# A change to a kernel

A Trainium2 kernel in Tile. Each change is traced through the code before it is run; then its result is given, and at the end why.

## The inputs

From the reference program:

~~~python
kernel_name = 'mk_conv_seq_d2_conv_nchw512_ba0c9a'
def setup_inputs(seed: int = 0):
    np.random.seed(seed)
    _w = jnp.asarray
    def _rec_inputs():
        import jax
        import jax.numpy as jnp
        _gk = jax.random.key(seed)
        x = -0.0003929 + 0.9999 * jax.random.normal(jax.random.fold_in(_gk, 1), (8, 512, 64, 64), jnp.float32)
        return x
    x = _rec_inputs()
    def _L0_conv_setup():
        import jax, jax.numpy as jnp
        import numpy as np
        B, C, H, W = (8, 512, 64, 64)
        K = 8
        def conv1x1(x, w, b):
            return jnp.einsum('bchw,oc->bohw', x, w) + b[None, :, None, None]
        def maxpool2x2(x):
            b, c, h, w = x.shape
            return x.reshape(b, c, h // 2, 2, w // 2, 2).max(axis=(3, 5))
        key = jax.random.key(seed)
        ks = jax.random.split(key, 9)
        Cqk, Cv = (C // K, C // 2)
        sc = lambda fan_in: 1.0 / np.sqrt(fan_in)
        return {'x': jax.random.normal(ks[0], (B, C, H, W), jnp.float32), 'Wf': jax.random.normal(ks[1], (Cqk, C), jnp.float32) * sc(C), 'bf': jnp.zeros((Cqk,), jnp.float32), 'Wg': jax.random.normal(ks[2], (Cqk, C), jnp.float32) * sc(C), 'bg': jnp.zeros((Cqk,), jnp.float32), 'Wh': jax.random.normal(ks[3], (Cv, C), jnp.float32) * sc(C), 'bh': jnp.zeros((Cv,), jnp.float32), 'Wv': jax.random.normal(ks[4], (C, Cv), jnp.float32) * sc(Cv), 'bv': jnp.zeros((C,), jnp.float32), 'gamma': jnp.float32(0.5)}
    _L0_conv_all = _L0_conv_setup()
    _L0_conv_in = {k: v for k, v in _L0_conv_all.items() if k in ('Wf', 'bf', 'Wg', 'bg', 'Wh', 'bh', 'Wv', 'bv', 'gamma', )}
    del _L0_conv_all
    def _L1_conv_setup():
        import jax, jax.numpy as jnp
        import numpy as np
        PARAM = 10.0
        EPS = 1e-10
        def delu(x):
            return PARAM * jax.nn.relu(x) + jnp.exp(PARAM * jnp.minimum(x, 0.0))
        key = jax.random.key(seed)
        ks = jax.random.split(key, 8)
        B, C, H, W = (8, 512, 64, 64)
        d = C // 8
        x = jax.random.normal(ks[0], (B, C, H, W), dtype=jnp.float32)
        wq = jax.random.normal(ks[1], (d, C), dtype=jnp.float32) * 0.02
        bq = jnp.zeros((d,), dtype=jnp.float32)
        wk = jax.random.normal(ks[2], (d, C), dtype=jnp.float32) * 0.02
        bk = jnp.zeros((d,), dtype=jnp.float32)
        wv = jax.random.normal(ks[3], (C, C), dtype=jnp.float32) * 0.02
        bv = jnp.zeros((C,), dtype=jnp.float32)
        gamma = jnp.zeros((1,), dtype=jnp.float32) + 0.5
        return {'x': x, 'wq': wq, 'bq': bq, 'wk': wk, 'bk': bk, 'wv': wv, 'bv': bv, 'gamma': gamma}
    _L1_conv_all = _L1_conv_setup()
    _L1_conv_in = {k: v for k, v in _L1_conv_all.items() if k in ('wq', 'bq', 'wk', 'bk', 'wv', 'bv', 'gamma', )}
    del _L1_conv_all
    return {
        "x": x,
        "L0_conv_Wf": _L0_conv_in["Wf"],
        "L0_conv_bf": _L0_conv_in["bf"],
        "L0_conv_Wg": _L0_conv_in["Wg"],
        "L0_conv_bg": _L0_conv_in["bg"],
        "L0_conv_Wh": _L0_conv_in["Wh"],
        "L0_conv_bh": _L0_conv_in["bh"],
        "L0_conv_Wv": _L0_conv_in["Wv"],
        "L0_conv_bv": _L0_conv_in["bv"],
        "L0_conv_gamma": _L0_conv_in["gamma"],
        "L1_conv_wq": _L1_conv_in["wq"],
        "L1_conv_bq": _L1_conv_in["bq"],
        "L1_conv_wk": _L1_conv_in["wk"],
        "L1_conv_bk": _L1_conv_in["bk"],
        "L1_conv_wv": _L1_conv_in["wv"],
        "L1_conv_bv": _L1_conv_in["bv"],
        "L1_conv_gamma": _L1_conv_in["gamma"],
    }
~~~

## The kernel

This version passes the check below. Parts that the changes do not touch are left out, as marked.

~~~python
from contextlib import ExitStack
import concourse.bass as bass
import concourse.tile as tile
from concourse import mybir
from concourse._compat import with_exitstack
from concourse.masks import make_identity
F32 = mybir.dt.float32
U16 = mybir.dt.uint16
AF = mybir.ActivationFunctionType
ALU = mybir.AluOpType
AX = mybir.AxisListType
PARAM = 10.0
EPS = 1e-10
P = 128
QP = 32
CH = 512
# ... lines 17 to 39 left out
):
    nc = tc.nc
    B, C, H, W = x.shape
    N = H * W
    D = WfT.shape[1]
    CV = WhT.shape[1]
    KT = C // P
    VT = CV // P
    NCHUNK = N // CH
    M = N // 4
    MT = M // P
    NT = CH // P
    TOTAL = B * NCHUNK
    HN = CH // 2
# ... lines 54 to 78 left out
    def winograd_weights(name, a11, a12, a21, a22, shape):
        t = const.tile([P, 4] + shape, F32, name=name)
        s1, s2, s3, s4 = (t[:, i] for i in range(4))
# ... lines 82 to 122 left out
    w_v7, form_w_v7 = winograd_weights(
        "w_v7", *(w_v[:, j, bass.ts(i, C // 2)] for i in range(2) for j in range(2)), [C // 2]
# ... lines 125 to 139 left out
    def prepare_late(i):
        if i == 0:
            nc.gpsimd.tensor_scalar(w_v, w_v, g0, None, ALU.mult)
        elif i < 5:
# ... lines 144 to 151 left out
    def run(ctx, general):
        xa = ctx.enter_context(tc.tile_pool(name="xa", bufs=1))
        xb = ctx.enter_context(tc.tile_pool(name="xb", bufs=1))
        yc = ctx.enter_context(tc.tile_pool(name="yc", bufs=2))
        image = ctx.enter_context(tc.tile_pool(name="image", bufs=2))
        qpool = ctx.enter_context(tc.tile_pool(name="qpool", bufs=5))
        work1 = ctx.enter_context(tc.tile_pool(name="work1", bufs=1))
        work = ctx.enter_context(tc.tile_pool(name="work", bufs=2))
        temp = ctx.enter_context(tc.tile_pool(name="temp", bufs=7))
        turned = ctx.enter_context(tc.tile_pool(name="turned", bufs=1))
        small = ctx.enter_context(tc.tile_pool(name="small", bufs=4))
# ... lines 163 to 176 stand in the diff
            w_fg = work1.tile([P, VT, CH], F32, tag="o", name="w_fg").rearrange("p v n -> p (v n)")
            w_fg = w_fg[:, 0:CH].rearrange("p (k n) -> p k n", k=KT)
            nc.scalar.dma_start(out=w_fg[:, :, 0:D], in_=WfT.rearrange("(k p) o -> p k o", p=P))
            nc.scalar.dma_start(out=w_fg[:, :, D : 2 * D], in_=WgT.rearrange("(k p) o -> p k o", p=P))
            w_h = work1.tile([P, 2, CH], F32, tag="r", name="w_h").rearrange("p i n -> p (i n)")
# ... lines 182 to 186 left out
        def blocks(name, tag):
            return work1.tile([P, 4, HN], F32, tag=tag, name=name)
        LEAD = NCHUNK + 1
        x_a, x_b = {}, {}
        def load_a(a):
            b, j = divmod(a, NCHUNK)
            if a == LEAD - 2:
                x_a[a] = xb.tile([P, KT, CH], F32, tag="xb", name=f"xa_{a}")
            elif a < LEAD - 2 and a % 3 < 2:
                if a == 0:
                    x_a["early"] = work1.tile([P, 2, KT, CH], F32, tag="E", name="x_early")
# ... lines 198 to 200 left out
            if a == 0:
                for k in range(KT):
                    nc.sync.dma_start(out=x_a[a][:, k, :], in_=xr[b, :, k, bass.ts(j, CH)])
            else:
                if a == 1 and not general:
                    nc.gpsimd.tensor_copy(x_a[a][0:1, 0, 0:1], w_fg[0:1, 0, 2 * D - 1 : 2 * D])
                nc.sync.dma_start(out=x_a[a], in_=xr[b, :, :, bass.ts(j, CH)])
        def waits(s):
            return TOTAL - NCHUNK <= s < TOTAL - 1
        def load_b(s):
# ... lines 211 to 214 left out
                x_b[s] = xb.tile([P, KT, CH], F32, tag="xb", name=f"xb_{s}")
            nc.sync.dma_start(out=x_b[s], in_=xr[b, :, :, bass.ts(j, CH)])
        st = {}
        fs, vps, spills = {}, {}, {}
        th, es, sums, totals, rq, rtots, te, os_, to = ({} for _ in range(9))
        pxs, x_last, stored, late = [], {}, {}, {}
# ... lines 221 to 227 left out
        def image_of(a):
            b, j = divmod(a, NCHUNK)
            if j == 0 and b not in st:
                st[b] = {
                    "g": image.tile([P, MT // 2, P], F32, tag="g", name=f"g_{b}"),
                    "vT": image.tile([P, MT, CV], F32, tag="vT", name=f"vT_{b}"),
                    "ks": image.tile([P, NCHUNK], F32, tag="ks", name=f"ks_{b}"),
# ... lines 235 to 266 left out
        def a_conv(a):
            b, j = divmod(a, NCHUNK)
            v, slots, chains, acc, todo = {}, {}, {}, {}, []
            def at(t, fn, *args):
                todo.append((t, fn, args))
# ... lines 272 to 287 left out
            s_early = a < LEAD - 1
            def sums(first, last):
# ... lines 290 to 301 left out
            def h(r, n):
                return acc["h"][:, n, r - 1, :]
            def into(to_, c, op):
                nc.vector.tensor_tensor(to_, to_, chains[c], op)
            def first_20():
                tag = "o" if s_early and a % 2 else "h"
                acc["h"] = work1.tile([P, 2, VT, HN], F32, tag=tag, name=f"h_{a}")
                nc.scalar.activation(h(2, 0), chains["A"], AF.Identity, bias=b_h[:, 1:2])
            def first_01():
                acc["fg"] = scratch(f"fg_{a}")[:, 0:HN]
                nc.scalar.copy(acc["fg"], chains["B"])
# ... lines 313 to 317 left out
            def last_01():
                nc.vector.scalar_tensor_tensor(
                    acc["fg"], chains["C"], b_fg, acc["fg"], ALU.add, ALU.subtract
                )
            def out_g():
                g = acc["fg"]
                up = slice(D, 2 * D)
                nc.vector.scalar_tensor_tensor(
                    g[up], chains["A"][up], b_fg[up], acc["fg"][up], ALU.add, ALU.max
# ... lines 327 to 331 left out
            def out_f():
                f = acc["f"] = scratch(f"fs_{a}")
                nc.scalar.activation(
                    parity(f[0:D], 0), rows_of(chains["A"][0:D]), AF.Identity, bias=b_fg[0:D]
                )
                nc.scalar.copy(parity(f[0:D], 1), rows_of(acc["fg"][0:D]))
                spills[a] = f
            def out_pool():
                vp = vps[a] = work1.tile([P, VT, P], F32, tag="vp", name=f"vp_{a}")
                m = scratch(f"hm_{a}").rearrange("p (v n) -> p v n", v=VT)
                nc.vector.tensor_tensor(m, acc["h"][:, 0], acc["h"][:, 1], ALU.max)
                m = m.rearrange("p v (n c) -> p c v n", c=2)
                nc.vector.tensor_tensor(vp, m[:, 0], m[:, 1], ALU.max)
            at(8.2, sums, 0, 4)
            at(8.21, sums, 4, 14)
            t_first = (24.0, 24.8, 27.5) if s_early else (17.9, 18.4, 20.5)
            for i, (t, ps) in enumerate((
                (t_first[0], (3, 8, 1, 14, 17) if s_early else (1, 3, 8, 14, 17)),
                (28.25 if s_early else 18.43, (4, 2) if s_early else (2, 4)), (23.4, (5, 7, 11)), (26.4, (6, 10)),
# ... lines 351 to 357 left out
            at(t_first[2], lambda: into(h(2, 1), "E", ALU.add))
            at(t_first[2] + (1.9 if s_early else 0.5), lambda: into(h(2, 1), "A", ALU.subtract))
            at(t_first[2] + (1.91 if s_early else 0.51), lambda: into(h(2, 1), "B", ALU.subtract))
            if s_early:
                zeroth[a] = todo[0]
                first = [todo[1]] + [x for x in todo if x[1] in (first_20, first_01, first_11_21)]
                first += [x for x in todo if x[1] is product and x[2][0] in (1, 3, 8, 14, 17, 2, 4)]
                first += todo[-3:]
                todo[:] = [x for x in todo if x not in first][1:]
                firsts[a] = sorted(first, key=lambda x: x[0])
# ... lines 368 to 375 stand in the diff
            at(31.7, lambda: into(h(2, 0), "D", ALU.add))
            at(31.8, out_g)
# ... lines 378 to 383 left out
        def load_f(n):
            f = work1.tile([P, CH], F32, tag="f", name=f"f_{n}")
# ... lines 386 to 388 left out
        def split_v(a):
            w = work1.tile([P, 2, CH], U16, tag="w0", name=f"wv_{a}").rearrange("p h n -> p (h n)")
            w = halves["v", a] = w[:, 0 : 2 * CV]
            w = w.rearrange("p (h v n) -> p h v n", h=2, v=VT)
            nc.scalar.copy(w, vps[a].bitcast(U16).rearrange("p v (n h) -> p h v n", h=2))
        def turn_v(a):
            u = work1.tile([P, 2 * NT, P], U16, tag="u0", name=f"uv_{a}")[:, 0 : 2 * VT, :]
            turned_halves["v", a] = u
            nc.sync.dma_start_transpose(out=u, in_=halves["v", a])
        def join_v(a):
            b, j = divmod(a, NCHUNK)
            v = st[b]["vT"][:, j, :].bitcast(U16).rearrange("p (v c h) -> p h v c", v=VT, h=2)
            nc.scalar.copy(v, turned_halves["v", a].rearrange("p (h v) c -> p h v c", h=2))
        def a_turn(a):
            b, j = divmod(a, NCHUNK)
            vT = bank(f"pvT_{a}")
            for v in range(VT):
                nc.tensor.transpose(vT[:, bass.ts(v, P)], vps[a][:, v, :], ident)
            nc.scalar.copy(st[b]["vT"][:, j, :], vT[:, 0:CV])
        def sums_of_v(b):
            hm = MT // 2
            a11, a12, a21, a22 = (
                st[b]["vT"][:, bass.ts(j, hm), bass.ts(i, P)] for i in range(2) for j in range(2)
            )
            s1, s2, s3, s4 = (
# ... lines 414 to 421 stand in the diff
            if "E" not in late:
                late["E"] = work1.tile([P, MT, CH], F32, tag="E", name="E")
            return late["E"]
        def weigh(s, i):
            g = st[s // NCHUNK]["g"]
            sc = [wide(f"s_{s}_{i}_{e}", 2 * i + e) for e in range(2)]
# ... lines 428 to 433 left out
        def weigh_general(s, t):
            g = st[s // NCHUNK]["g"]
            sc = [bank(f"s_{s}_{t}_{e}") for e in range(2)]
            for e in range(2):
                nc.tensor.matmul(
                    sc[e], fs[s][half(e), bass.ts(t, P)], g[half(e), :, :], start=True, stop=True
                )
            nmaxs = []
            for e in range(2):
                nmaxs.append(small.tile([P, 1], F32, tag="nmax", name=f"nmax_{s}_{t}_{e}"))
# ... lines 444 to 447 left out
            for e in range(2):
                p = scratch(f"p_{s}_{t}_{e}")
                nc.scalar.activation(p, sc[e], AF.Exp, bias=nmaxs[0])
                tr = bank(f"tr_{s}_{t}_{e}").rearrange("p (i n) -> p i n", n=P)
                for i in range(MT // 2):
                    nc.tensor.transpose(tr[:, i, :], p[:, bass.ts(i, P)], ident)
                for i in range(MT // 2):
                    nc.vector.tensor_copy(es[s][:, 2 * i + e, bass.ts(t, P)], tr[:, i, :])
# ... lines 456 to 458 left out
        def sum_of_e(s, m):
            if m == 2:
                r = sums[s] = work1.tile([P, 2, CH], F32, tag="r", name=f"r_{s}")
                nc.vector.tensor_tensor(r, es[s][:, 0:2, :], es[s][:, 2:4, :], ALU.add)
            elif m < MT:
                nc.vector.tensor_tensor(sums[s], sums[s], es[s][:, m : m + 2, :], ALU.add)
            else:
                r = sums[s]
                nc.vector.tensor_tensor(r[:, 0, :], r[:, 0, :], r[:, 1, :], ALU.add)
        def by_quarters(s):
# ... lines 469 to 478 stand in the diff
                    start=True, stop=True,
                )
        def invert(s):
# ... lines 482 to 488 stand in the diff
            nc.sync.dma_start(out=d, in_=rq[s][0:P:QP, :])
            u = rtots[s] = work1.tile([P, CH], F32, tag="rb", name=f"rb_{s}")
            nc.sync.dma_start(out=u, in_=d.rearrange("(o i) n -> o (i n)", o=1).to_broadcast([P, CH]))
        def spread_now(s):
            rtots[s] = bank(f"rtot_{s}")
            for i in range(NT):
                row = ident[:, i * QP : i * QP + 1].to_broadcast([P, P])
                nc.tensor.matmul(
                    rtots[s][:, bass.ts(i, P)], row, rq[s], start=True, stop=True
                )
        def look(s):
            pt = totals[s]
            nc.scalar.activation(pt, pt, AF.Copy, accum_out=chk[:, 0, s : s + 1])
            nc.scalar.activation(pt, rq[s], AF.Copy, accum_out=chk[:, 1, s : s + 1])
        def block(s, i, j):
            return es[s][:, bass.ts(i, MT // 2), bass.ts(j, HN)]
        def normalize_block(s, i, j):
            b = block(s, i, j)
            r = rtots[s][:, bass.ts(j, HN)].unsqueeze(1).to_broadcast([P, MT // 2, HN])
            nc.vector.tensor_tensor(b, b, r, ALU.mult)
        def sums_of_e(s, i):
            if i == 1:
                te[s] = {1: block(s, 0, 0), 2: block(s, 1, 0), 3: block(s, 1, 1)}
                te[s][5] = blocks(f"T1_{s}", "T1")
                nc.vector.tensor_tensor(te[s][5], block(s, 0, 1), block(s, 0, 0), ALU.subtract)
            elif i == 2:
                te[s][6] = blocks(f"T2_{s}", "T2")
                nc.vector.tensor_tensor(te[s][6], block(s, 1, 1), te[s][5], ALU.subtract)
            elif i == 3:
                te[s][7] = blocks(f"T3_{s}", "T3")
                nc.vector.tensor_tensor(te[s][7], block(s, 1, 1), block(s, 0, 1), ALU.subtract)
            else:
                te[s][4] = blocks(f"T4_{s}", "T4")
                nc.vector.tensor_tensor(te[s][4], te[s][6], block(s, 1, 0), ALU.subtract)
# ... lines 523 to 562 stand in the diff
                if i in outs:
                    at(t_out, outs[i])
        def project(s, at, t, t_store):
            m = {}
            def of_x(i, j):
                return x_b[s][:, 2 * i : 2 * i + 2, bass.ts(j, HN)]
            def product(i):
                o, u = os_[s], to[s]
                b = {
                    1: o[:, 0, 0:HN], 2: o[:, 1, 0:HN], 3: o[:, 1, HN:CH],
                    4: u[:, 3], 5: u[:, 0], 6: u[:, 1], 7: u[:, 2],
# ... lines 574 to 580 stand in the diff
                        a[:, k, :], w_v7[i][:, bass.ts(k, P)], b, start=not more and k == 0,
                        stop=True, skip_group_check=more or k > 0,
                    )
            def evict(ij):
                u = scratch(f"n{ij[0]}{ij[1]}_{s}").rearrange("p (k n) -> p k n", k=2)
# ... lines 586 to 593 left out
            def add_rest():
                for k in range(2):
                    x = x_b[s][:, k, HN:CH]
# ... lines 597 to 599 left out
            def store():
                b, j = divmod(s, NCHUNK)
                nc.sync.dma_start(out=outr[b, :, :, bass.ts(j, CH)], in_=x_b[s])
# ... lines 603 to 611 left out
            at(t + t_add[1], add, (1, 0), 4, ALU.subtract)
            at(t + t_add[2], add, (1, 1), 7, ALU.add)
            at(t + t_add[3], add_rest)
            if s < TOTAL - 1:
# ... lines 616 to 622 stand in the diff
                    start=(i == 0), stop=(i == KT - 1),
                )
            pks[s] = pk
        def features_exp(s):
            e, pk = s % 2, pks[s]
            ex, r = pks[s] = scratch(f"e_{s}"), scratch(f"r_{s}")
            nc.scalar.activation(ex, pk, AF.Exp, bias=b10_kq[:, e : e + 1], scale=PARAM)
            nc.scalar.activation(r, pk, AF.Relu, bias=b10_kq[:, e : e + 1], scale=PARAM)
        def features_sum(s):
# ... lines 632 to 635 left out
            nc.vector.scalar_tensor_tensor(
                kk, ex, 1.0, r, ALU.min, ALU.add, accum_out=st[b]["ks"][:, j : j + 1]
            )
        def copy_q(s):
            q = half(1 - s % 2)
            nc.scalar.copy(qq[s // 2][q, :], kk[q, :])
        def split_k(s):
            k = half(s % 2)
            w = work1.tile([P, 4, CH], U16, tag="h", name=f"wk_{s}")
            halves["k", s] = w
            w = w[:, 0:2]
            nc.scalar.copy(w[k], kk[k].bitcast(U16).rearrange("p (n h) -> p h n", h=2))
        def turn_k_halves(s):
# ... lines 649 to 652 left out
        def join_k(s):
# ... lines 654 to 658 left out
        def split_x(s, k):
            w = halves[s, k] = work1.tile([P, 2, CH], U16, tag=f"w{k}", name=f"w_{s}_{k}")
            nc.scalar.copy(w, x_b[s][:, k, :].bitcast(U16).rearrange("p (n h) -> p h n", h=2))
        def turn_halves(s, k):
            u = turned_halves[s, k] = work1.tile(
                [P, 2 * NT, P], U16, tag=f"u{k}", name=f"u_{s}_{k}"
            )
            nc.sync.dma_start_transpose(out=u, in_=halves[s, k].rearrange("p h n -> p (h n)"))
        def join_x(s, k):
# ... lines 668 to 671 left out
            nc.scalar.copy(v[:, k], u)
        def turn_x(s):
            pxs[:] = [bank(f"px_{s}_{t}") for t in range(NT)]
            for t in range(NT):
                for k in range(KT):
                    nc.tensor.transpose(pxs[t][:, bass.ts(k, P)], x_b[s][:, k, bass.ts(t, P)], ident)
        def copy_x(s):
            xTs[s] = turned.tile([P, NT, C], F32, tag="xT", name=f"xT_{s}")
            for t in range(NT):
                if t < NT // 2:
                    nc.vector.tensor_copy(xTs[s][:, t, :], pxs[t])
# ... lines 683 to 689 stand in the diff
            kTs[s] = work.tile([P, NT, D], F32, tag="kT", name=f"kT_{s}")
            nc.scalar.copy(kTs[s], pt[:, :, half(s % 2)])
        def gather(s, at, t, t_out):
# ... lines 693 to 699 stand in the diff
                        start=(t < 2), stop=(t >= NT - 2),
                    )
            def out():
                if j == 0:
                    nc.vector.tensor_copy(G, m["pg"])
                else:
                    nc.vector.tensor_tensor(G, G, m["pg"], ALU.add)
            at(t, product)
            at(t_out, out)
        def load_wv1(b):
            if b < B - 1:
# ... lines 711 to 715 left out
        def start_kb(b):
            s = st[b]
            kp = small.tile([P, 1], F32, tag="kp", name=f"kp_{b}")
            ks = s["ks"].rearrange("p (j e) -> p e j", e=2)
            for e in range(2):
                nc.vector.tensor_reduce(kp[half(e)], ks[half(e), e, :], AX.X, ALU.add)
# ... lines 722 to 730 left out
        def turn_G_now(b, at, t):
            s = st[b]
            def product():
                pt = bank(f"pGT_{b}").rearrange("p (k d) -> p k d", d=P)[:, :, 0:D]
                for k in range(KT):
                    nc.tensor.matmul(
                        pt[:, k, :], s["G"][:, bass.ts(k, P)], two, start=True, stop=True
# ... lines 738 to 741 left out
        def turn_G(b, at, ts):
# ... lines 743 to 756 left out
            def out():
                gT = s["gT"] = work1.tile([P, KT, D], F32, tag="gT", name=f"gT_{b}")
# ... lines 759 to 763 left out
            for t, fn in zip(ts, (split, turn, join, out)):
                at(t, fn)
        def make_KV(b, at, t, t_out, t_copy):
            s = st[b]
            hc = C // 2
            def product():
                pkv = s["pkv"] = bank(f"pkv_{b}")
                for k in range(KT):
                    for h in range(2):
                        nc.tensor.matmul(
                            pkv[half(h), 0:hc], s["gT"][:, k, :], s["w_v1"][:, k, bass.ts(h, hc)],
                            start=(k == 0), stop=(k == KT - 1),
                        )
            def out():
                kv = s["kv"] = work1.tile([P, C], F32, tag="kv", name=f"kv_{b}")
                for h in range(2):
                    c = bass.ts(h, hc)
# ... lines 781 to 785 left out
            def copy():
                kv = s["kv"]
                nc.scalar.copy(kv[half(1), 0:hc], kv[half(0), 0:hc])
            at(t, product)
            at(t_out, out)
            at(t_copy, copy)
# ... lines 792 to 798 stand in the diff
                        qq[pair][:, bass.ts(i, P)], start=True, stop=True,
                    )
            def inversion():
                rd = scratch(f"rq_pd_{pair}")[:, 0:P]
                nc.vector.reciprocal(rd, m["pd"])
                d = rows.tile([2 * NT, P], F32, tag="rn", name=f"rn_{pair}_row")
                nc.sync.dma_start(out=d, in_=rd[0 : P : QP // 2, :])
                rn = m["rn"] = scratch(f"rn_{pair}")
                for e in range(2):
                    row = d.rearrange("(i e) n -> e i n", e=2)[e : e + 1]
                    nc.sync.dma_start(
                        out=rn[half(e)].rearrange("p (i n) -> p i n", n=P),
                        in_=row.to_broadcast([D, NT, P]),
                    )
            def out():
                nc.vector.tensor_tensor(qq[pair], qq[pair], m["rn"], ALU.mult)
            at(t, product)
            at(t_invert, inversion)
            at(t_out, out)
        def finish(pair, ks, at, t, t_out):
            b, jp = divmod(pair, NCHUNK // 2)
            m = {}
            def product():
                kv = st[b]["kv"]
                y = m["y"] = yc.tile([P, 2, 2, CH], F32, tag="y", name=f"y_{pair}_{ks[0]}")
                for i, k in enumerate(ks):
                    for e in range(2):
                        pa = wide(f"pa_{pair}_{k}_{e}", 2 * k + e)
                        hf = half(1 - e)
# ... lines 828 to 847 stand in the diff
                at(t_out, out)
        def place(s, *tiles):
            b, j = divmod(s, NCHUNK)
            x_last[s] = []
            for t in tiles:
                k, n = len(x_last[s]), t.shape[1]
                nc.sync.dma_start(out=t, in_=outr[b, :, k : k + n, bass.ts(j, CH)])
                stored.setdefault(s, []).append((t, k, n))
                x_last[s] += [t[:, i, :] for i in range(n)]
        def place_first(s):
            place(s, *(
                work1.tile([P, 2, HN], F32, tag=f"B{k}", name=f"x1_{s}_{k}").rearrange(
# ... lines 860 to 862 left out
        def place_small(s, tag):
            place(s, *(
                work1.tile([P, 1, CH], F32, tag=f"{tag}{k}", name=f"x1_{s}_{k}") for k in range(KT)
            ))
        def place_half(s, *tags):
            place(s, *(work1.tile([P, 2, CH], F32, tag=t, name=f"x1_{s}_{t}") for t in tags))
        def place_two(s):
            e = work1.tile([P, MT, CH], F32, tag="E", name=f"x1_{s}")
            place(s, e[:, 0:KT, :])
            place(s + 1, e[:, KT:MT, :])
        def divisors(pair):
            if "d" not in late:
                late["d"] = bank("d").rearrange("p (i t e) -> p i t e", t=NT, e=2)[:, 0 : NCHUNK // 2]
            for t in range(NT):
                nc.tensor.matmul(
                    late["d"][:, pair % (NCHUNK // 2), t, :], qq[pair][:, bass.ts(t, P)],
                    kb[:, 0:P:D], start=True, stop=True,
                )
        def invert_divisors(n):
            if n == 0:
                late["rd"] = small.tile([P, NCHUNK // 2, NT, 2], F32, tag="rd", name="rd")
            i = slice(2 * n, 2 * n + 2)
            nc.vector.reciprocal(late["rd"][:, i], late["d"][:, i])
        def spread(pair):
            u = scratch(f"u_{pair}")
            r = late["rd"][:, pair % (NCHUNK // 2)].rearrange("p t e -> p (t e)")
            nc.scalar.copy(
                u.rearrange("p (i d) -> p i d", d=D), r.unsqueeze(2).to_broadcast([P, 2 * NT, D])
            )
            sp = late[pair] = bank(f"sp_{pair}")
            for t in range(NT):
                nc.tensor.transpose(sp[:, bass.ts(t, P)], u[:, bass.ts(t, P)], ident)
        def scale(pair):
            nc.vector.tensor_tensor(qq[pair], qq[pair], late[pair], ALU.mult)
        def finish_last(pair, k):
            b, jp = divmod(pair, NCHUNK // 2)
            for e in range(2):
                pa = bank(f"pa_{pair}_{k}_{e}")
                hf = half(1 - e)
                nc.tensor.matmul(
                    pa, st[b]["kv"][hf, bass.ts(k, P)], qq[pair][hf, :], start=True, stop=True
                )
                x = x_last[2 * pair + e][k]
                if k < KT - 1:
                    nc.vector.tensor_tensor(x, x, pa, ALU.add)
                else:
                    y = scratch(f"y_{pair}_{e}")
                    nc.scalar.copy(y, pa)
                    nc.gpsimd.tensor_tensor(x, x, y, ALU.add)
        def store_last(pair, h):
            for s in (2 * pair, 2 * pair + 1):
                b, j = divmod(s, NCHUNK)
                for t, k, n in stored[s]:
                    if n == KT:
                        t, k, n = t[:, bass.ts(h, KT // 2), :], h * KT // 2, KT // 2
                    if k // (KT // 2) == h:
                        nc.sync.dma_start(out=outr[b, :, k : k + n, bass.ts(j, CH)], in_=t)
        def step(s):
            here, after = 0 <= s < TOTAL, 0 <= s + 1 < TOTAL
            a = s + LEAD
            b, j = divmod(s, NCHUNK)
            b_c = b - 1
# ... lines 925 to 931 stand in the diff
                at(0.5, load_b, s)
            if TOTAL - NCHUNK <= s < TOTAL - 1:
# ... lines 934 to 937 left out
                at(32.15, load_a, a + 1)
            if c_here and here and j == 0:
# ... lines 940 to 953 stand in the diff
                if a <= TOTAL and s:
                    at(-0.1, sums_of_e, s, 2)
            if 0 <= s - 1 < TOTAL:
                late_k = waits(s - 1)
                if late_k:
# ... lines 959 to 962 left out
                elif here:
                    at(11.95 if a <= TOTAL else 0.1, copy_q, s - 1)
                else:
                    at(-0.5, features_exp, s - 1)
                    at(-0.4, features_sum, s - 1)
                    at(-0.39, copy_q, s - 1)
                if late_k:
                    for i, k in enumerate((2, 3, 0, 1)):
                        at(13.2 + 0.1 * i, join_x, s - 1, k)
                elif here:
                    at(11.9 if a <= TOTAL else -0.45, join_x, s - 1, 3)
                    at(12.0 if a <= TOTAL else 1.8, join_x, s - 1, 0)
                    at(12.1 if a <= TOTAL else 2.3, join_x, s - 1, 1)
                    if a <= TOTAL:
                        at(11.8, join_x, s - 1, 2)
                if here:
                    if late_k:
                        at(29.3, turn_k, s - 1)
# ... lines 981 to 987 stand in the diff
                    turn_G(b_c, at, (18.65, 18.75, 32.5, 38.7))
                else:
# ... lines 990 to 992 left out
            if s == TOTAL - NCHUNK:
                at(8.0, late["out"])
# ... lines 995 to 1007 stand in the diff
                    at(30.7, *zeroth[a + 2][1:2], *zeroth[a + 2][2])
                if a >= LEAD - 1:
# ... lines 1010 to 1012 left out
                if here:
# ... lines 1014 to 1036 left out
            if after:
                n = s + 1
                if here:
# ... lines 1040 to 1043 left out
                if not here:
                    t, t_invert = 24.85, 24.86
                elif s == 0:
                    t, t_invert = 20.5, 20.6
                elif a == TOTAL:
                    t, t_invert = 21.2, 22.6
# ... lines 1050 to 1056 stand in the diff
                    at(29.15, spread_now, n)
# ... lines 1058 to 1064 stand in the diff
                at(36.7 if a < TOTAL and n else 33.6, sums_of_e, n, 1)
                if not (a < TOTAL and n):
                    at(36.0, sums_of_e, n, 2)
            if here:
                project(s, at, *((20.9, 31.15) if a < TOTAL else (24.8, 37.6)))
                if not waits(s):
                    at(33.0 if a < TOTAL else 35.0, features, s)
                    if s < TOTAL - 1:
                        at(37.2, features_exp, s)
                        at(37.3, features_sum, s)
                        at(37.4, split_k, s)
                        at(37.5, turn_k_halves, s)
                if s < TOTAL - 1:
                    for i, k in enumerate((2, 3, 0, 1)):
                        at((30.0 if a < TOTAL else 33.8) + i, split_x, s, k)
                        at((30.1 if a < TOTAL else 33.9) + i, turn_halves, s, k)
                    if not waits(s) and a >= TOTAL:
                        at(37.35, join_x, s, 2)
# ... lines 1083 to 1088 left out
            first = TOTAL - NCHUNK
            if s == TOTAL - 4:
                at(30.0, load_wv1, B - 1)
            if s == TOTAL - 2:
                at(37.3, place_first, first)
# ... lines 1094 to 1102 stand in the diff
                stored[s - 1] = [(x_b[s - 1], 0, KT)]
                at(-0.45, copy_x, s - 1)
                at(0.1, turn_k, s - 1)
                at(0.2, start_kb, B - 1)
                gather(s - 1, at, 0.25, 0.35)
                at(0.4, divisors, pairs[0])
                turn_G_now(B - 1, at, 0.5)
                at(0.6, divisors, pairs[1])
                at(0.7, invert_divisors, 0)
                make_KV(B - 1, at, 0.9, 1.2, 1.2)
# ... lines 1113 to 1124 left out
                        at(10.5 + i, scale, pairs[i + 2])
                    for h in range(2):
                        at(8.5 + 4 * i + 2 * h, store_last, p, h)
# ... lines 1128 to 1134 stand in the diff
            weights = product_weights(w_fg, w_h, work1.tile([P, 2, P * 4], F32, tag="T1", name="spare").rearrange("p i n -> p (i n)").rearrange("p (i n) -> p i n", n=P))
        load_a(0)
        load_a(1)
        for a in range(2):
            a_conv(a)
            if not general:
                next(weights)
            _, fn, args = zeroth[a]
            fn(*args)
        for _, fn, args in firsts.pop(0):
# ... lines 1145 to 1157 left out
    with tc.tile_pool(name="row", bufs=1, space=bass.MemoryType.PSUM) as last:
# ... lines 1159 to 1174 left out
def kernel(**inputs):
# ... lines 1176 to 1192 left out
    args.append(nc.dram_tensor("out_0_dram", _OUT[0], dt, kind="ExternalOutput").ap())
# ... lines 1194 to 1197 left out
~~~

## The check

Each version is built for the chip and then run in the instruction-level simulator with its race detector on. The run must end, and the outputs must be finite and agree with the reference within bounds. A version can fail by a data race, a semaphore race, a deadlock, NaN or inf, wrong values, a read of memory that it has not written, or a refusal by the build. The simulator fills memory that was never written with NaN and refuses most reads of bytes that still belong to an earlier tile. Tile gives a tile its slot at its first write; tiles of one tag take their slots in the order in which the code first writes them, while other ready work may be reordered; a deadlock over slots is found when the kernel is built.

## Change 1, to the kernel above

~~~diff
--- before.py
+++ after.py
@@ -163,14 +163,19 @@
         rows = ctx.enter_context(tc.tile_pool(name="rows", bufs=2, space=bass.MemoryType.DRAM))
         spilled = ctx.enter_context(tc.tile_pool(name="spilled", bufs=12, space=bass.MemoryType.DRAM))
         psum = ctx.enter_context(tc.tile_pool(name="psum", bufs=1, space=bass.MemoryType.PSUM))
-        ring = {"next": 0, "wide": 0}
+        ring = {"next": 0, "of": (0, 8), "steady": False}
         def bank(name, tag=None):
             if tag is None:
-                tag = f"m{ring['next'] % ring['size']}"
+                first, n = ring["of"]
+                tag = f"m{first + ring['next'] % n}"
                 ring["next"] += 1
             return psum.tile([P, CH], F32, tag=tag, name=name)
+        def fixed(i, late=None):
+            if ring["steady"]:
+                return f"m{i}"
+            return None if late is None or ring["of"] == (0, 8) else f"m{late}"
         def wide(name, i):
-            return bank(name, None if i > 3 or ring["size"] == 8 else f"m{4 + i}")
+            return bank(name, f"m{4 + i}" if ring["of"] == (0, 4) and i < 4 else None)
         def scratch(name):
             return temp.tile([P, CH], F32, tag="t", name=name)
         if not general:
@@ -368,8 +373,8 @@
             at(24.7, lambda: into(acc["fg"], "A", ALU.add))
             at(24.71, lambda: into(h(2, 0), "B", ALU.add))
             at(24.72, first_10)
-            at(27.41, lambda: into(h(1, 1), "A", ALU.subtract))
-            at(27.42, lambda: into(h(1, 0), "B", ALU.add))
+            at(26.95, lambda: into(h(1, 1), "A", ALU.subtract))
+            at(26.96, lambda: into(h(1, 0), "B", ALU.add))
             at(29.15, lambda: into(h(1, 0), "A", ALU.add))
             at(30.81, lambda: into(h(1, 1), "B", ALU.subtract))
             at(29.1, last_01)
@@ -414,8 +419,9 @@
                 work1.tile([P, hm, P], F32, tag=f"S{i}", name=f"S{i}_{b}") for i in range(1, 5)
             )
             nc.gpsimd.tensor_tensor(s1, a21, a22, ALU.add)
-            nc.gpsimd.tensor_tensor(s2, s1, a11, ALU.subtract)
-            nc.gpsimd.tensor_tensor(s4, a12, s2, ALU.subtract)
+            nc.gpsimd.tensor_tensor(s4, a11, a12, ALU.add)
+            nc.gpsimd.tensor_tensor(s4, s1, s4, ALU.subtract)
+            nc.gpsimd.tensor_tensor(s2, a11, s1, ALU.subtract)
             nc.gpsimd.tensor_tensor(s3, a11, a21, ALU.subtract)
             st[b]["v7"] = {1: a11, 2: a12, 3: s4, 4: a22, 5: s1, 6: s2, 7: s3}
         def exponentials():
@@ -469,10 +475,10 @@
             return s < TOTAL - NCHUNK
         def total(s):
             if not by_quarters(s):
-                totals[s] = bank(f"tot_{s}")
+                totals[s] = bank(f"tot_{s}", fixed(2, 2))
                 nc.tensor.matmul(totals[s], ones, sums[s][:, 0, :], start=True, stop=True)
                 return
-            pt = totals[s] = bank(f"tot_{s}")[:, 0:P]
+            pt = totals[s] = bank(f"tot_{s}", fixed(2, 2))[:, 0:P]
             for i in range(NT):
                 nc.tensor.matmul(
                     pt[bass.ts(i, QP), :], ones[:, 0:QP], sums[s][:, 0, bass.ts(i, P)],
@@ -482,7 +488,7 @@
             if by_quarters(s):
                 rq[s] = work1.tile([P, P], F32, tag="rq", name=f"rq_{s}")
             else:
-                rq[s] = rtots[s] = bank(f"rtot_{s}")
+                rq[s] = rtots[s] = bank(f"rtot_{s}", fixed(0, 0))
             nc.vector.reciprocal(rq[s], totals[s])
         def spread_inverses(s):
             d = rows.tile([NT, P], F32, tag="rd", name=f"rd_{s}")
@@ -523,40 +529,38 @@
         def attend(s, at, ts):
             v7, hm, m = st[s // NCHUNK]["v7"], MT // 2, {}
             def product(i):
-                m[i] = bank(f"M{i}_{s}")[:, 0:HN]
+                more = i in (6, 7)
+                if not more:
+                    m[i] = bank(f"M{i}_{s}", fixed(*{1: (1, 1), 2: (0, 0), 3: (2, 2), 4: (1, 1), 5: (6,)}[i]))[:, 0:HN]
+                a = m[{6: 2, 7: 3}.get(i, i)]
                 for k in range(hm):
                     nc.tensor.matmul(
-                        m[i], v7[i][:, k, :], te[s][i][:, k, :], start=(k == 0), stop=(k == hm - 1)
+                        a, v7[i][:, k, :], te[s][i][:, k, :], start=not more and k == 0,
+                        stop=k == hm - 1, skip_group_check=more,
                     )
-                if i == 1:
-                    m["m1"] = scratch(f"m1_{s}")
-                    nc.scalar.copy(m["m1"][:, 0:HN], m[1])
+                if i == 2:
+                    m["u"] = scratch(f"m_{s}")
+                    nc.scalar.copy(m["u"][:, 0:HN], m[2])
                 if i == 3:
-                    os_[s] = work1.tile([P, VT, CH], F32, tag="o", name=f"o_{s}")
-                    nc.scalar.copy(os_[s][:, 0, HN:CH], m[3])
+                    nc.scalar.copy(m["u"][:, HN:CH], m[3])
             def out_2():
-                o = os_[s]
-                nc.vector.tensor_tensor(o[:, 0, 0:HN], m["m1"][:, 0:HN], m[2], ALU.add)
+                o = os_[s] = work1.tile([P, VT, CH], F32, tag="o", name=f"o_{s}")
+                nc.vector.tensor_tensor(o[:, 0, 0:HN], m["u"][:, 0:HN], m[1], ALU.add)
             def out_6():
-                m["u3"] = scratch(f"u3_{s}")
-                m["u2"] = m["m1"][:, HN:CH]
-                nc.vector.tensor_tensor(m["u2"], m["m1"][:, 0:HN], m[6], ALU.add)
+                c = m["c"] = m["u"][:, HN:CH]
+                nc.vector.tensor_tensor(c, c, m[2], ALU.add)
+            def out_7():
+                to[s] = blocks(f"to_{s}", "T2")
+                nc.scalar.copy(to[s][:, 2], m[3])
+                nc.vector.tensor_tensor(to[s][:, 1], os_[s][:, 0, 0:HN], m[3], ALU.add)
+            def out_4():
+                o, u = os_[s], to[s]
+                nc.vector.tensor_tensor(u[:, 3], m["c"], m[4], ALU.add)
+                nc.vector.tensor_tensor(o[:, 1, 0:HN], u[:, 1], u[:, 3], ALU.subtract)
             def out_5():
-                o = os_[s]
-                nc.vector.tensor_tensor(o[:, 0, HN:CH], o[:, 0, HN:CH], m["u2"], ALU.add)
-                nc.vector.tensor_tensor(o[:, 0, HN:CH], o[:, 0, HN:CH], m[5], ALU.add)
-                to[s] = blocks(f"to_{s}", "T1")
-                nc.vector.tensor_tensor(to[s][:, 0], o[:, 0, HN:CH], o[:, 0, 0:HN], ALU.subtract)
-            def out_7():
-                o, u3 = os_[s], m["u3"][:, 0:HN]
-                nc.vector.tensor_tensor(u3, m["u2"], m[7], ALU.add)
-                nc.vector.tensor_tensor(o[:, 1, HN:CH], u3, m[5], ALU.add)
-            def out_4():
-                o, u3 = os_[s], m["u3"][:, 0:HN]
-                nc.vector.tensor_tensor(o[:, 1, 0:HN], u3, m[4], ALU.subtract)
-                nc.vector.tensor_tensor(to[s][:, 1], o[:, 1, HN:CH], to[s][:, 0], ALU.subtract)
-                nc.vector.tensor_tensor(to[s][:, 2], o[:, 1, HN:CH], o[:, 0, HN:CH], ALU.subtract)
-                nc.vector.tensor_tensor(to[s][:, 3], to[s][:, 1], o[:, 1, 0:HN], ALU.subtract)
+                o, u = os_[s], to[s]
+                nc.vector.tensor_tensor(u[:, 0], m[5], m["c"], ALU.subtract)
+                nc.vector.tensor_tensor(o[:, 1, HN:CH], u[:, 1], u[:, 0], ALU.add)
             outs = {2: out_2, 6: out_6, 5: out_5, 7: out_7, 4: out_4}
             for i, (t, t_out) in ts.items():
                 at(t, product, i)
@@ -574,7 +578,7 @@
                 }[i]
                 more = i in (6, 5, 3)
                 if not more:
-                    m[i] = bank(f"N{i}_{s}").rearrange("p (k n) -> p k n", k=2)
+                    m[i] = bank(f"N{i}_{s}", fixed(*{1: (1, 1), 2: (0,), 4: (3,), 7: (2,)}[i])).rearrange("p (k n) -> p k n", k=2)
                 a = m[1] if more else m[i]
                 for k in range(2):
                     nc.tensor.matmul(
@@ -616,7 +620,7 @@
                 at(t_store, store)
         def features(s):
             e = s % 2
-            pk = bank(f"pk_{s}")
+            pk = bank(f"pk_{s}", fixed(6))
             for i in range(KT):
                 nc.tensor.matmul(
                     pk, w_kqk[:, i, e * D : (e + 2) * D], x_b[s][:, i, :],
@@ -683,7 +687,6 @@
                 else:
                     nc.scalar.copy(xTs[s][:, t, :], pxs[t])
         def turn_k(s):
-            ring["next"] += s < TOTAL - 1
             pt = bank(f"pkT_{s}").rearrange("p (t n) -> p t n", n=P)
             for t in range(NT):
                 nc.tensor.transpose(pt[:, t, :], kk[:, bass.ts(t, P)], ident)
@@ -693,7 +696,7 @@
             b, j = divmod(s, NCHUNK)
             G, m = st[b]["G"], {}
             def product():
-                pg = m["pg"] = bank(f"pg_{s}")
+                pg = m["pg"] = bank(f"pg_{s}", fixed(0))
                 for t in range(NT):
                     nc.tensor.matmul(
                         pg[half(t % 2), :], kTs[s][:, t, :], xTs[s][:, t, :],
@@ -792,7 +795,7 @@
         def normalize(pair, at, t, t_invert, t_out):
             m = {}
             def product():
-                pd = m["pd"] = bank(f"pd_{pair}")[:, 0:P]
+                pd = m["pd"] = bank(f"pd_{pair}", fixed(3))[:, 0:P]
                 for i in range(NT):
                     nc.tensor.matmul(
                         pd[bass.ts(i, QP), :], kb[:, D - QP // 2 : D + QP // 2],
@@ -828,20 +831,13 @@
                         nc.tensor.matmul(
                             pa, kv[hf, bass.ts(k, P)], qq[pair][hf, :], start=True, stop=True
                         )
-                        if k == 2 and e == 0 and t < 9.0:
-                            m["pa"] = pa
-                        else:
-                            nc.scalar.copy(y[:, i, e, :], pa)
-            def copy():
-                nc.vector.tensor_copy(m["y"][:, 0, 0, :], m["pa"])
+                        nc.scalar.copy(y[:, i, e, :], pa)
             def out():
                 nc.gpsimd.dma_start(
                     out=outr[b, :, ks[0] : ks[0] + 2, bass.ts(jp, 2 * CH)],
                     in_=m["y"].rearrange("p k e n -> p k (e n)"), accum_op=ALU.add,
                 )
             at(t, product)
-            if ks[0] == 2 and t < 9.0:
-                at(11.85, copy)
             if t_out is None:
                 late["out"] = out
             else:
@@ -925,7 +921,8 @@
             c_here = 0 <= b_c < B
             pair = (b_c * NCHUNK + j) // 2
             work = []
-            ring["size"] = 4 if a < TOTAL else 8
+            ring["of"] = (0, 4) if s < 0 else (3, 5) if here else (0, 8)
+            ring["steady"] = here and a < TOTAL
             def at(t, fn, *args):
                 work.append((t, len(work), fn, args))
             if here and s <= TOTAL - NCHUNK:
@@ -940,14 +937,14 @@
                 at(0.6, load_wv1, b_c)
             if here:
                 ts = {
-                    1: (0.0, None), 2: (1.7, 4.0), 3: (3.45, None), 6: (8.8, 11.9), 5: (10.5, 14.0),
-                    7: (12.2, 14.3), 4: (13.9, 15.9),
+                    1: (0.0, None), 2: (1.7, 4.0), 3: (3.45, None), 6: (8.8, 10.7), 7: (10.5, 12.4),
+                    4: (12.2, 14.1), 5: (15.8, 17.7),
                 } if a <= TOTAL else {
-                    1: (0.0, None), 2: (1.7, 4.0), 3: (3.9, None), 6: (14.4, 16.1), 5: (16.2, 20.5),
-                    7: (17.9, 21.8), 4: (19.6, 22.5),
+                    1: (0.0, None), 2: (1.7, 4.0), 3: (3.9, None), 6: (14.4, 16.1), 7: (16.2, 17.9),
+                    4: (17.9, 19.7), 5: (19.6, 22.5),
                 }
                 if s == 0:
-                    ts.update({5: (4.0, 4.6), 6: (4.1, 4.5), 7: (4.2, 4.7), 4: (4.3, 4.8)})
+                    ts.update({6: (4.0, 4.5), 7: (4.1, 4.6), 4: (4.2, 4.7), 5: (4.3, 4.8)})
                 attend(s, at, ts)
                 at(-0.15 if a <= TOTAL and s else -0.6, sums_of_e, s, 3)
                 at(5.6 if a <= TOTAL and s else 0.3, sums_of_e, s, 4)
@@ -981,7 +978,7 @@
                     else:
                         at(3.6, join_k, s - 1)
                 if here:
-                    gather(s - 1, at, *((30.9, 32.6) if late_k else (15.8, 17.6) if a <= TOTAL else (12.6, 13.5)))
+                    gather(s - 1, at, *((30.9, 32.6) if late_k else (13.9, 16.0) if a <= TOTAL else (12.6, 13.5)))
             if c_here and here and j == 0:
                 at(3.6 if a < TOTAL else 0.2, start_kb, b_c)
                 if a < TOTAL:
@@ -995,13 +992,14 @@
             if c_here and here and j == 1 and a <= TOTAL:
                 make_KV(b_c, at, 5.5, 5.55, 6.0)
             if c_here and here and j == 0:
-                normalize(pair, at, 16.1 if a < TOTAL else 12.65, 17.58 if a < TOTAL else 13.7, 35.9 if a < TOTAL else 38.6)
+                normalize(pair, at, 14.2 if a < TOTAL else 12.65, 15.95 if a < TOTAL else 13.7, 35.9 if a < TOTAL else 38.6)
             if c_here and here and j % 2 == 1 and j < NCHUNK - 1:
-                normalize(pair + 1, at, 16.1 if a <= TOTAL else 12.65, 17.58 if a < TOTAL else 22.6 if a <= TOTAL else 13.7, 35.9 if a < TOTAL else 38.6)
+                normalize(pair + 1, at, 14.2 if a <= TOTAL else 12.65, 15.95 if a < TOTAL else 22.6 if a <= TOTAL else 13.7, 35.9 if a < TOTAL else 38.6)
             if c_here and here and j % 2 == 1:
                 cover = a == TOTAL
-                finish(pair, (0, 1), at, 21.4 if cover else 8.0, 24.9 if cover else 8.15 if a < TOTAL else 22.6)
-                finish(pair, (2, 3), at, 32.4 if cover else 8.1, None if cover else 25.4 if a < TOTAL else 22.7)
+                t = 21.4 if cover else 9.2 if a > TOTAL else 8.0 if j == 1 else 3.6
+                finish(pair, (0, 1), at, t, 24.9 if cover else 22.6 if a >= TOTAL else 8.15 if j == 1 else 3.75)
+                finish(pair, (2, 3), at, 32.4 if cover else t + 0.1, None if cover else 22.7 if a >= TOTAL else 8.2 if j == 1 else 3.8)
             if 0 <= a < TOTAL:
                 if a + 2 < LEAD - 1:
                     a_conv(a + 2)
@@ -1050,7 +1048,7 @@
                 elif a > TOTAL and s % 2 == 0:
                     t, t_invert = 19.55, 19.6
                 else:
-                    t, t_invert = 16.0, 17.5
+                    t, t_invert = 14.1, 15.9
                 at(t, total, n)
                 at(t_invert, invert, n)
                 if n < 1:
@@ -1058,7 +1056,7 @@
                 elif by_quarters(n):
                     at(t_invert + 0.01, spread_inverses, n)
                 if not general:
-                    at(17.55 if 17.4 < t_invert < 18 and a < TOTAL else 26.0 if t_invert > 22 else 21.5, look, n)
+                    at(19.0 if t_invert == 15.9 and a < TOTAL else 26.0 if t_invert > 22 else 21.5, look, n)
                 ts = {0: (29.2, 29.3, 33.5, 33.52), 1: (29.35, 29.4, 31.7, 31.8)}
                 for i, t in zip((1, 0, 3, 2), ts.get(n, (36.6, 24.0, 32.3, 25.2) if a < TOTAL else (24.3, 26.0, 27.3, 29.2))):
                     at(t, normalize_block, n, i // 2, i % 2)
@@ -1094,9 +1092,9 @@
             if s == TOTAL - 1:
                 at(0.7, place_small, first + 1, "w")
                 at(5.0, place_small, first + 2, "u")
-                at(22.0, place_half, first + 3, "T2", "T3")
+                at(22.0, place_half, first + 3, "T1", "T3")
                 at(22.1, place_two, first + 5)
-                at(36.9, place_half, first + 4, "T1", "T4")
+                at(36.9, place_half, first + 4, "T2", "T4")
             if s == TOTAL:
                 pairs = [first // 2 + i for i in range(NCHUNK // 2)]
                 x_last[s - 1] = [x_b[s - 1][:, k, :] for k in range(KT)]
@@ -1128,7 +1126,6 @@
             for _, _, fn, args in sorted(work, key=lambda w: w[:2]):
                 fn(*args)
         if not general:
-            ring["size"] = 8
             busy = bank("busy")[:, 0:P]
             for _ in range(18):
                 nc.tensor.matmul(busy, ones, ones, start=True, stop=True)
~~~

### Trace

**Step 1, hunks in order.**
- Ring: `ring["size"]` becomes `ring["of"]=(first, n)` plus `steady`; `fixed` is new; `wide` is changed.
- `a_conv`: two `into` calls move from 27.41/27.42 to 26.95/26.96 (chains A and B, tag h or o).
- `sums_of_v`: s2 and s4 get new formulas (tags S2, S4).
- `total` and `invert`: tags m2 and m0.
- `attend`: products 6 and 7 accumulate into M2 and M3, outputs are rewritten, and `to` moves from T1 to T2.
- `project`, `features`, `gather`, `normalize`: fixed tags N1 m1, N2 m0, N4 m3, N7 m2, pk m6, pg m0, pd m3.
- `turn_k`: the ring bump goes. `finish`: the delayed DVE copy goes.
- `step`: ring (0,4), (3,5) or (0,8), and new times for attend, gather, normalize, finish, total and look.
- `place_half`: T1 and T2 are swapped. The `size = 8` line before `busy` goes.

**Step 2, signs.** With A the v blocks, `s1 = A21+A22`. The new s4 is `s1-(A11+A12)`, the negative of the old `A12-s2`. The new s2 is `A11-s1`, also a negative. Call the old products P1..P7. Then product 3 gives -P3 and product 6 gives -P6. `s4` is written twice on GpSimd, the second time in place, by a same-shape elementwise op; each core works on its own partitions.

**Step 3, does the rewritten algebra give the same blocks?**
- `u[0:HN]` = P2 and `u[HN:]` = -P3, both copied before the accumulations.
- Product 6 makes M2 = P2-P6. Product 7 makes M3 = P7-P3.
- out_2: o11 = P1+P2.
- out_6: c = -P3+P2-P6.
- out_7: to[2] = P7-P3, and to[1] = P1+P2+P7-P3.
- out_4: to[3] = c+P4, and o21 = to1-to3 = P1+P6+P7-P4.
- out_5: to[0] = P5-c = P5+P3+P6-P2, and o22 = to1+to0 = P1+P5+P6+P7.

The old code had o12 = P1+P6+P5+P3, so to0 = o12-o11, to1 = o22-to0, to2 = o22-o12, and to3 = to1-o21. All match. `project` reads o11, o21, o22 and to0..3. It never reads o12 (`o[:, 0, HN:CH]`), which is now unwritten, so no NaN enters there.

**Step 4, accumulation bits.** Product 2 starts with `start=(k==0)`, which clears m0's bits and sets them on its 256 columns. Product 6 uses start=False on the same columns. The Trainium skill's PSUM page says a matmul without first_mm adds where the bit is set. Could another matmul clear bank m0 in between? M2 owns tag m0 until out_6, so no other tile is there. M3 in m2 has the same protection. The group check is skipped, as in `project`. The copy of m[2] is traced inside product(2), ahead of product 6, so Tile orders the WAR.

**Step 5, operands.** Each DVE op reads at most one PSUM tensor: (u, m1), (c, m2), (o, m3), (c, m4), (m5, c). Outputs are SBUF fp32. That is legal.

**Step 6, order at s=0.** Times: out_2 and product 6 at 4.0, products 7, 4, 5 at 4.1, 4.2, 4.3, outputs 6, 7, 4, 5 at 4.5..4.8. `to[s]` exists from out_7, before out_4 and out_5. `os_` exists from out_2, before out_7. te[0][4] is made at 0.3 and te[0][7] at -0.6.

**Step 7, T1 and T2.** te6 in T2 is last read by product 6 (8.8, or 14.4 late). `to` takes T2 at 12.4, or 17.9 late. The next te6 is traced at 36.0 or in the next step at -0.1, after the project that starts at 20.9 or 24.8. te5 in T1 is read by product 5 at 15.8 or 19.6; the next T1 writer is at 33.6 or later. At s=63, place_half on T1/T3 is at 22.0, after product 5 (19.6) and product 7 (16.2). T2/T4 is at 36.9, the time formerly given to the tag holding `to`. The swap is consistent.

**Step 8, fixed banks in a middle step.** m0: M2 1.7-10.7, pg 13.9-16.0, then N2. m1: M1 0-4.0, M4 12.2-14.1, then N1. m2: M3 3.45-12.4, tot 14.1 to look at 19.0, then N7. m3: pd 14.2-15.95. m6: M5 15.8-17.7, pk 33.0. No overlap on m0..m2. m3 and m6 are shared with the ring m3..m7, where a meeting costs a wait; the ring's chain allocation is left out.

**Step 9, late steps, s=57, 59, 61.** The else branch gives total at 14.1 and invert at 15.9. `fixed(2, 2)` puts tot in m2, while M3 needs product 7 at 16.2 and out_7 at 17.9. `rtot` at 15.9 wants m0 before out_6 at 16.1. Is this a slot cycle? tot waits for product 7 and out_7; these read te7, v7, o11 and M3, none of which comes from tot or rtot. rtot waits for out_6, which reads only c and M2. The waiting items have no say over the releasing ones, and other ready work may be reordered ahead. No true cycle exists; the cost is time. At s=56, 58, ... total at 19.55 follows out_7. At s=55, 21.2 and 22.6 are clear.

**Step 10, moved reads.** total(n) moves from 16.0 to 14.1, so the fold in `sum_of_e(n, MT)` must be traced before it. Those calls are in left-out lines. The same holds for products between 26.95 and 27.41 in `a_conv`: the printed batch (6, 10) at 26.4 precedes both times, and the rest is left out. Neither shows a fault.

**Step 11, finish.** For j=3,5,7 with a < TOTAL it moves to 3.6. qq[pair] was normalized at 35.9 two steps earlier, and kv dates from j=1 at 6.0. For j=1 with a < TOTAL it stays at 8.0, after 6.0. Each y is fully copied by ACT before its DMA, so removing `copy` leaves no hole. gather at 13.9 follows join_x (11.8..12.1) and join_k (3.6).

**Step 12, temp.** One scratch lives 1.7-17.7 where m1 and u3 lived 0-15.9; the count of seven is not strained. In the last step ring (0,8) makes `fixed` return None, so old behaviour holds. Any left-out use of `ring["size"]` cannot be judged.

**Step 13, forecast.** The riskiest new access is product 6 accumulating into M2 long after product 2. It closes on `a = m[{6: 2, 7: 3}.get(i, i)]` with the tile still owning m0. The late m2/m0 overlap is second and closes by independence of the releasing work. The forecast is a pass, with residual doubt over unseen schedule times and slots.

Verdict before the run: it passes the check (chance of passing: 75 in 100).

### Result

The version deadlocked.

~~~text
DeadlockException: Deadlock detected!
Tile tot_58_17402 (needed by I-17403, InstMatmult from kernel.py::479) is waiting for a slot of tag 'm2' of pool 'psum' (bufs=1); all of that tag's slots are held by M3_57_17319.
Tile xb_58_17449 (needed by I-17450, InstDMACopy from kernel.py::221) is waiting for a slot of tag 'xb' of pool 'xb' (bufs=1); all of that tag's slots are held by xb_56_17112.
If the tiles on a line above must be live at the same time, raise bufs= for their tag or give some of them another tag.
  line 1191, in kernel: with tile.TileContext(nc) as tc:
~~~

## Trying a fix

The message puts `tot_58` behind `M3_57` in tag `m2`. Step 9 saw this meeting but cleared it. At s=57, a=66, so `steady` is false and `fixed(2, 2)` gives `m2`. The changed else branch traces `total` at 14.1, but `M3_57` is still needed by product 7 at 16.2 and `out_7` at 17.9. The waiting matmul thus stands before its own release on TensorE, and reordering did not rescue it. `invert` at 15.9 makes the same slip: `rtot_58` wants `m0` before `out_6` at 16.1 frees `M2_57`. Steps 59 and 61 repeat both. The `xb_58`/`xb_56` line is likely a consequence. Both requests must follow both releases; the even late steps already do so with 19.55 and 19.6, so those times keep the fixed banks.

~~~diff
--- before.py
+++ after.py
@@ -1046,5 +1046,5 @@
                 elif a == TOTAL:
                     t, t_invert = 21.2, 22.6
-                elif a > TOTAL and s % 2 == 0:
+                elif a > TOTAL:
                     t, t_invert = 19.55, 19.6
                 else:
~~~

At s=57, 59 and 61 `tot` now follows `out_7` by 1.65 and `rtot` follows `out_6` by 3.5. `look` at 21.5 and the first `normalize_block` at 24.3 still come later. No ring request moves, and steps up to 55 are untouched. The remaining risk is a second fault that the first one hid, in left-out late lines or in the last steps, where the ring changes to eight banks. Chance of passing: 82 in 100.

The patched version passed the check.

The run confirms that the deadlock is gone with 19.55/19.6 at s=57, 59 and 61; nothing ran on a chip. The patch cures the fault for the check. It gives up the earlier `total` and `invert` there and keeps the fixed banks. "Both requests must follow both releases" is too strong: `tot` in `m2` has only to follow `M3`'s release.

## Why change 1 failed

The message names the slot and its holder, and Tile's slot rule says the rest: a tag's single slot must be released before its next tile's first write. The message does not say why product 7 was not taken first; the patched run, which moves only these two requests, bears out that their place in the order decides. A request traced ahead of its holder's last uses can block the matmul that would free it, even with no data edge between them. Before the change, the late steps drew these tiles from eight rotating banks, so `tot` was not pinned to M3's bank.

On a chip. The build stops while the instructions are being ordered, so no program exists and nothing reaches a chip.

The trace in hindsight. Step 9 is where the forecast failed. It ruled "No true cycle exists; the cost is time" because it followed only data edges, and assumed that product 7 would be pulled ahead of the blocked tot matmul. Here it could not be: `run` stands inside `tc.manual_schedule(engines=ENGINES)`, which lists `PE`, so TensorE issues its instructions in the order in which the kernel wrote them.

The check to make was, in every branch, `at(t, total, n)` against the times of product 7 and `out_7` in that step, which are `7: (16.2, 17.9)` at s=57, 59 and 61, and `at(t_invert, invert, n)` against `out_6` wherever `rtot` takes `m0`. The neighbouring branches, 19.55 and 21.2, both come after `out_7` and made 14.1 the odd one out.

Step 13 repeated the error by closing the m2/m0 overlap with "independence of the releasing work". The patched version moves both requests in one edit, so whether m0 alone would have deadlocked was not run. Step 8 made the same unsupported assumption for m3 and m6, where it said that "a meeting costs a wait"; a slot wait can also deadlock, though the message names neither tag and the patched version passed with both shared.

To carry over. When a change pins tiles to fixed one-slot tags, list for every branch of the schedule the holder's last traced access and the next tile's first write. If the request is traced first, do not close it on the lack of a data dependency: the releasing work may stand behind the request on its engine, or behind other work that waits for it.
